# A change to a kernel

A Trainium2 kernel in raw Bass. Each change is traced through the code before it is run; then its result is given, and at the end why.

## The inputs

The reference program's inputs, by name, type and shape:

~~~text
x: float32 [8, 128, 512]
itok_B_2_6: int32 [8]
L0_cond_W_gate: float32 [1376, 512]
L0_cond_W_up: float32 [1376, 512]
L0_cond_W_down: float32 [512, 1376]
L0_cond_A_gate: float32 [1, 16, 16, 512]
L0_cond_B_gate: float32 [1, 16, 1376, 16]
L0_cond_A_up: float32 [1, 16, 16, 512]
L0_cond_B_up: float32 [1, 16, 1376, 16]
L0_cond_A_down: float32 [1, 16, 16, 1376]
L0_cond_B_down: float32 [1, 16, 512, 16]
L0_ffn_ln_w: float32 [512]
L0_ffn_gate_w: float32 [1792, 512]
L0_ffn_up_w: float32 [1792, 512]
L0_ffn_down_w: float32 [512, 1792]
~~~

## The kernel

This version passes the check below. Parts that the changes do not touch are left out, as marked.

~~~python
from contextlib import ExitStack
import concourse.bass as bass
from concourse import mybir
TOK, H, R, RANK, B = 1024, 512, 16, 16, 8
P = 128
KT = H // P
FC, FF = 11, 14
CH = 512
CR = 1376 - (FC - 1) * P
NC, NF = FC - 1, FF
G1, G2 = NC, NC + NF
S1, S2 = G1 - 2, G2 - 2
KS = 96
# ... lines 14 to 18 left out
KF = FF // 2
# ... lines 20 to 25 left out
PASSES = ((0, 0), (0, 1), (1, 0))
RING_C = (XT1, XT2, X22, XT3, XT4)
RING_F = (X11, XT1, XT2, X21, X22, XT3, XT4)
def build(nc, xT_in, idx_in, wsh_in, w0_in, wgu_in, wd_in, vs_in, vj_in, agu_in, bgu_in, ad_in, bd_in, lnw_in, out):
# ... lines 30 to 33 left out
    with ctx:
        def sb(name, shape, dt, where=ctx):
            return where.enter_context(nc.sbuf_tensor(name, shape, dt))
        def sem(name):
            return ctx.enter_context(nc.semaphore(name))
# ... lines 39 to 41 left out
        mask = sb("mask", [P, CH], f32)
        lnw = sb("lnw", [P, KT], f32)
        stat = sb("stat", [P, 2], f32)
        eps = sb("eps", [P, 1], f32)
        idx = sb("idx", [1, B], i32)
        xs = sb("xs", [P, 7, 2, 2, CH], f32r)
# ... lines 48 to 52 left out
        with ExitStack() as way:
            sb("skip_t", [P, 2, CH], f32, way)
            rt = sb("rt", [P, 2, CH], f32, way)
        with ExitStack() as way:
            xres = sb("xres", [P, 4, CH], f32, way)
        with ExitStack() as way:
            wsh_lo = sb("short_w_lo", [P, KT * 2 * 2 * P], f32r, way)
        mu = sb("mu", [P, 2, 2, CH], f32)
# ... lines 61 to 63 left out
        with ExitStack() as way:
# ... lines 65 to 67 left out
            tgu = sb("tgu", [P, 2, 2, CH], f32r, way)
            tneg = sb("tneg", [P, 2, CH], f32r, way)
# ... lines 70 to 79 left out
        with ExitStack() as way:
            sb("skip_0c", [P, TOK], f32, way)
            xa0 = sb("xa0", [P, KT, CH], f32, way)
            xa1 = sb("xa1", [P, KT, CH], f32, way)
            sb("skip_5", [P, TOK], f32, way)
            xsum_c = sb("xsum_c", [P, 4, 2, CH], f32, way)
# ... lines 86 to 88 left out
            agu_raw = sb("agu_raw", [P, B, 2, KT, RANK], f32, way)
        with ExitStack() as way:
            sb("skip_0", [P, 2, TOK], f32, way)
            xsum_f = sb("xsum_f", [P, 4, 2, CH], f32, way)
            sb("skip_6", [P, 3, TOK], f32, way)
            nx1 = sb("nx1", [P, KT, CH], f32, way)
            nx0 = sb("nx0", [P, KT, CH], f32, way)
            sqr = sb("sqr", [P, 2, CH], f32, way)
        with ExitStack() as way:
            sb("skip_11", [P, 11, TOK], f32, way)
            ad_raw = sb("ad_raw", [P, B, FC * RANK], f32, way)
        act = sb("act", [P, FF, TOK], f32)
        bank = [ctx.enter_context(nc.psum_tensor(f"bank{i}", [P, CH], f32)) for i in range(8)]
        A_BANK, B_BANK, G_BANK = [bank[0], bank[1]], [bank[2], bank[4]], [bank[5], bank[6]]
        L_BANK = bank[7]
        SHORT_BANK = [[bank[0], bank[5]], [bank[3], bank[1]]]
        UNIT_BANK = [(bank[3], bank[1]), (bank[6], bank[4]), (bank[2], bank[7]), (bank[6], bank[4])]
        Y_BANK = [[bank[0], bank[1], bank[2], bank[3]], [bank[4], bank[5], bank[6], bank[7]]]
        T_BANK = [bank[7], bank[6]]
        N_BANK = [bank[0], bank[3]]
        DA_BANK, DB_BANK, DG_BANK = [bank[3], bank[7]], [bank[0], bank[2]], [bank[5], bank[1]]
        xa, nx = [xa0, xa1], [nx0, nx1]
        raw, stk = [raw0, raw1], [stk0, stk1]
        wsh_raw = xsum_c[:, 0, :, :].rearrange("p a b -> p (a b)")[:, 0:2 * KT * CR].rearrange(
            "p (k g m) -> p k g m", g=2, k=KT)
        w0_flat = ws[:, 1, :, :, :].rearrange("p c s m -> p (c s m)")[:, 0:6 * 4 * P].rearrange("p (k s x) -> p k s x", k=3, s=2)
        w0_raw = wraw[:, :, :, :].rearrange("p a b n -> p (a b n)").rearrange("p (k x) -> p k x", k=KT)
        wsh = [part.rearrange("p (k g q m) -> p k g q m", k=KT, g=2, q=2)
               for part in (xs[:, XT3, :, :, :].rearrange("p s k n -> p (s k n)"), wsh_lo[:, :])]
        wsh_w = [part.rearrange("p k g q m -> p (k g) q m")[:, :, :, 0:CR] for part in wsh]
        raw_kg = wsh_raw.rearrange("p k g m -> p (k g) m").unsqueeze(2).to_broadcast([P, 2 * KT, 2, CR])
        def w0(s, k):
            return w0_flat[:, k, s, :] if k < 3 else w0_3[:, s, :]
        def w0_tile(s, k, g, i):
            return w0(s, k)[:, (2 * g + i) * P:(2 * g + i + 1) * P]
        def lora_a(s, b):
            at = CR + RANK * (b % 2)
            return wsh[s][:, :, :, b % 4 // 2, at:at + RANK].rearrange("p k g r -> p g k r")
        w10 = [[wdc[:, FC - 1, s, :] for s in range(2)]] + [[w10_more[:, i, s, :] for s in range(2)] for i in range(3)]
        vraw = wdr[:, :, :].rearrange("p a n -> p (a n)").rearrange("p (c m) -> p c m", m=256)
        jraw = wraw[:, :, :, :].rearrange("p a b n -> p (a b) n")
# ... lines 130 to 134 left out
        def act_at(f, t):
            return act[:, f, t * CH:(t + 1) * CH]
# ... lines 137 to 139 left out
        def slot_f(u, part):
            s = u % 14
            return xs[:, RING_F[s // 2], part, s % 2, :]
        DOWN = (("11", None, 0, DA_BANK), ("nt1", 3, None, DG_BANK), ("nt2", 1, None, DB_BANK), ("22", 2, None, DG_BANK),
                ("t3", 0, None, DB_BANK), ("21", None, 1, DA_BANK), ("t4", None, 2, DB_BANK))
        def down_op(i):
            name, k = DOWN[i // KF][0], i % KF
            return act_at(k + KF if name in ("21", "22") else k, 0 if name in ("11", "t3", "21") else 1)
        def down_w(i, part):
            form, j = DOWN[i // KF][1:3]
            return vs[:, i % KF, form, part, :] if j is None else ws[:, j % 2, i % KF, part, :]
        def xres_0(h):
            return act_at(KF + h, 1)
# ... lines 153 to 163 left out
        def a_bank(g):
            return (bank[7], bank[3])[g % 2] if g in (S1 + 2, S1 + 3) else A_BANK[g % 2]
# ... lines 166 to 170 left out
        s_idx, s_lnw, s_lnws, s_mask, s_warm = sem("idx_loaded"), sem("lnw_loaded"), sem("lnw_scaled"), sem("mask_made"), sem("warm_made")
# ... lines 172 to 174 left out
        s_x0_ld, s_x1_ld = [sem(f"x_half_0_loaded_{k}") for k in range(KT)], [sem(f"x_half_1_loaded_{k}") for k in range(2)]
        s_w0_ld, s_wsh_ld = [sem(f"first_w_loaded_{k}") for k in range(KT)], sem("short_w_loaded")
# ... lines 177 to 185 left out
        s_wsh_hi, s_wsh_lo, s_short = sem("short_w_hi"), sem("short_w_lo"), sem("short_projected")
# ... lines 187 to 208 left out
        s_ug, s_uu, s_us, s_um = sem("unit_gate"), sem("unit_up"), sem("unit_silu"), sem("unit_act")
        s_z, s_pre, s_res = sem("last_product"), sem("residual_with_copy"), sem("residual_added")
# ... lines 211 to 218 left out
        def _(sp):
# ... lines 220 to 243 left out
            for k in range(KT):
                sp.dma_start(xa0[:, k, :], xT_in[0, :, k, :]).then_inc(s_x0_ld[k], 16)
                sp.dma_start(w0_raw[:, k], w0_in[k]).then_inc(s_w0_ld[k], 16)
            sp.wait_ge(s_idx, 16)
            which = []
            for t in range(2):
                for b in range(4 * t, 4 * t + 4):
                    which.append(sp.value_load(idx[0:1, b:b + 1], min_val=0, max_val=R - 1))
                    sp.dma_start(agu_raw[:, b], agu_in[ds(which[b], 1)].rearrange(
                        "o p (g k r) -> (o p) g k r", g=2, k=KT)).then_inc(s_agu_ld[t], 16)
# ... lines 254 to 300 left out
            for j in range(3):
# ... lines 302 to 307 left out
                if j == 0:
                    sp.wait_ge(s_c22f, S2 // 2)
                    sp.wait_ge(s_c12f, S2 // 2)
                    for h in range(4):
                        sp.dma_start(xres[:, h, :], xT_in[1, :, h, :]).then_inc(s_xr_ld[h], 16)
# ... lines 313 to 315 left out
            for h in range(4):
                sp.dma_start(xres_0(h), xT_in[0, :, h, :]).then_inc(s_x0r_ld[h], 16)
            for h in range(4):
                sp.wait_ge(s_res, h + 1)
                sp.dma_start(out[1, :, h, :], xres[:, h, :]).then_inc(s_out[h], 16)
            for h in range(3):
                sp.wait_ge(s_res, h + 5)
                sp.dma_start(out[0, :, h, :], xres_0(h)).then_inc(s_out[h], 16)
            sp.wait_ge(s_res, 8)
            sp.dma_start(out[0, :, 3, 0:256], xres_0(3)[:, 0:256]).then_inc(s_out[3], 16)
# ... lines 326 to 329 left out
        def _(pool):
# ... lines 331 to 340 left out
            nc.gpsimd.memset(v32(tgu[KS:P, :, :, :]), 0.0).then_inc(s_pad, 1)
            nc.gpsimd.memset(v32(stk0[KS:P, :, :]), 0.0).then_inc(s_pad, 1)
            nc.gpsimd.memset(v32(stk1[KS:P, :, :]), 0.0).then_inc(s_pad, 1)
            nc.gpsimd.memset(v32(tneg[KS:P, :, :]), 0.0).then_inc(s_pad, 1)
# ... lines 345 to 347 left out
        def _(a):
# ... lines 349 to 365 left out
            def ca(j):
                a.wait_ge(s_q1, j + 1)
                if j >= 2:
                    a.wait_ge(s_c21[j % 2], j // 2)
                if j == 0:
                    a.wait_ge(s_us, 3)
                elif j == 1:
                    a.wait_ge(s_um, 4)
                elif j in (S1, S1 + 1):
                    a.wait_ge(s_ev, 3 if j == S1 else 5)
                elif j in (S1 + 2, S1 + 3):
                    a.wait_ge(s_save, j - S1 - 1)
                copy(B_BANK[j % 2][:, :], sqr[:, j % 2, :] if j in (S1 + 2, S1 + 3) else A_BANK[j % 2][:, :]).then_inc(s_ca, 1)
# ... lines 379 to 382 left out
            def cm(j):
                a.wait_ge(s_g, j + 1)
                if j == 0:
                    a.wait_ge(s_um, 3)
# ... lines 387 to 407 left out
                elif j >= 2:
                    a.wait_ge(s_c12f, j // 2)
                copy(mu[:, j % 2, 1, :], B_BANK[j % 2][:, :]).then_inc(s_cu, 1)
            def silu(out_ap, in_ap, scale=1.0):
                return nc.scalar.activation(out_ap, in_ap, ACT.Silu, scale=scale)
            def c11(j):
                a.wait_ge(s_q2, j + 1)
                silu(act_at(tiles_of(j)[0], 0), a_bank(j)[:, :]).then_inc(s_c11[0], 1)
            def c21(j):
                a.wait_ge(s_p4, j + 1)
                silu(act_at(tiles_of(j)[1], 0), B_BANK[0][:, :], -1.0).then_inc(s_c21[0], 1)
            def c12(j):
                a.wait_ge(s_c12, j + 1)
                part = act_at(tiles_of(j)[0], 1)
                silu(part, part).then_inc(s_s12, 1)
            def c22(j):
                part = act_at(tiles_of(j)[1], 1)
# ... lines 425 to 430 stand in the diff
                    a.wait_ge(s_raw_ld[c % 2], 16 * B * ((c + 1) // 2))
                    if c == 2:
# ... lines 433 to 440 stand in the diff
            def unit_silu(n):
                a.wait_ge(s_ug, n + 1)
                silu(unit_act(n), UNIT_BANK[n][0][:, :]).then_inc(s_us, 1)
            def t_hi(t):
                a.wait_ge(s_tm, 2 * t + 2)
                flat = tgu[:, t, :, :].rearrange("p g n -> p (g n)")
                raw = traw[32 * t:32 * t + 32, :, :].rearrange("p a n -> p (a n)")
                copy(flat[0:32, :], raw).then_inc(s_thi, 1)
                copy(flat[32:64, :], raw).then_inc(s_thi, 1)
            def t_neg():
                a.wait_ge(s_tlo, 1)
                copy(tneg[0:KS, :, :], v32(tgu[0:KS, 0, :, :]), -1.0).then_inc(s_tneg, 1)
            def short_silu(t):
                a.wait_ge(s_shl, t + 1)
                silu(act_at(10, t)[0:CR, :], SHORT_BANK[t][0][0:CR, :]).then_inc(s_shs, 1)
            def hi_wd(n):
                a.wait_ge(s_wd_ld[n % 2], 16 * (n // 2 + 1))
# ... lines 458 to 473 left out
            def act_c_ready(eng, u):
# ... lines 475 to 478 left out
                elif n < 2:
                    eng.wait_ge(s_um, 1 + 2 * t + n)
# ... lines 481 to 494 left out
            def hi_down(i):
                name, k = DOWN[i // KF][0], i % KF
# ... lines 497 to 504 left out
                copy(slot_f(i, 0), down_op(i)).then_inc(s_ahi, 1)
            def copy_q1():
                a.wait_ge(s_use, product_end(0))
                for i in range(2):
                    copy(DB_BANK[i][:, :], DA_BANK[i][:, :]).then_inc(s_dca, 1)
# ... lines 510 to 514 left out
            def copy_u2():
                a.wait_ge(s_use, product_end(2))
                a.wait_ge(s_vlo, KF)
                for i in range(2):
                    copy(du2[:, i, :], DB_BANK[i][:, :]).then_inc(s_dcu, 1)
# ... lines 520 to 530 left out
            def place_td(t):
                a.wait_ge(s_t, t + 1)
                for b in range(4):
                    first = t * CH + b * P
# ... lines 535 to 552 left out
                nc.scalar.activation(to, nx[t][:, h, :], ACT.Square).then_inc(s_sq, 1)
            def sum_hi(t):
                a.wait_ge(s_acc, 3 + 2 * t)
                copy(square_at(t, 0, 0), sqr[:, 0, :]).then_inc(s_sqhi, 1)
            def square_hi():
                a.wait_ge(s_ev, 8)
                nc.scalar.activation(square_at(1, 1, 0), nx1[:, 3, :], ACT.Square).then_inc(s_sqhi, 1)
            def rsqrt(t):
                a.wait_ge(s_nm, 1 + 2 * t)
                if t == 0:
                    a.wait_ge(s_warm, 3)
                    a.wait_ge(s_w10lo, 4)
                else:
                    a.wait_ge(s_nx, 4)
                nc.scalar.activation(rt[:, 1, :], N_BANK[t][:, :], ACT.Abs_reciprocal_sqrt, bias=eps[:, 0:1], scale=1.0 / H
                                     ).then_inc(s_rs, 1)
            def hi_x(ph, c, raw):
# ... lines 570 to 578 stand in the diff
                    copy(w0(0, k), w0_raw[:, k]).then_inc(s_w0hi, 1)
                a.wait_ge(s_x0_ld[k], 16)
# ... lines 581 to 587 stand in the diff
            for q in range(2):
                copy(wsh_w[0][:, :, q, :], raw_kg[:, :, q, :]).then_inc(s_wsh_hi, 1)
            a.wait_ge(s_agu_ld[0], 16 * 4)
            for b in range(4):
                hi_agu(b)
            a.wait_ge(s_x1_ld[0], 16)
            hi_x(0, X12, xa1[:, 0:2, :])
            a.wait_ge(s_x1_ld[1], 16)
            hi_x(0, X22, xa1[:, 2:4, :])
            stack_hi(0, 0)
            a.wait_ge(s_xsum[0], 1)
# ... lines 599 to 605 stand in the diff
            a.wait_ge(s_xsum[0], 2)
            hi_x(0, T_SLOT[1], xsum_c[:, 1])
            unit_silu(0)
            unit_silu(1)
            short_silu(0)
            a.wait_ge(s_raw0_ld[1], 16 * 4)
            stack_rows(0, 1, slice(0, 32))
# ... lines 613 to 619 stand in the diff
            stack_hi(1, 1)
            t_neg()
            unit_silu(2)
            unit_silu(3)
            short_silu(1)
            def last_block():
                a.wait_ge(s_xsum[0], 4)
# ... lines 627 to 633 stand in the diff
                    cm(j)
                    hi_down(1)
                    c21(j - 1)
                    c12(j - 1)
                elif j % 2 == 1:
                    c22(j - 1)
                    cm(j)
                    c12(j - 1)
                    c21(j - 1)
                else:
                    cm(j)
                if w_next(j) < last:
                    hi_a(w_of(w_next(j)))
                cu(j)
                if w_next(j) < last:
                    hi_b(w_of(w_next(j)))
                if S1 + 2 < j < S2 - 1 and j % 2 == 1:
                    hi_v((j - S1) // 2 - 1)
                if j % 2 == 0 and j != S1 + 2:
                    c11(j)
                if j == 0:
                    last_block()
                if j < S1 - 1:
# ... lines 657 to 663 stand in the diff
            for n in range(FC - 1):
                hi_wd(n)
                hi_ac(n)
                if n == 0:
                    cl(S1 - 1)
                elif n in (5, 7):
                    hi_a(G1 + (n - 5) // 2)
                elif n in (6, 8):
                    hi_b(G1 + (n - 6) // 2)
            for t in range(2):
                place_td(t)
            for v in range(4):
                hi_w10(v)
            hi_ac(10)
            for u in range(11, 18):
                hi_ac(u)
            nc.scalar.preload_act_table(ACT.Abs_reciprocal_sqrt)
# ... lines 681 to 705 left out
            ca(S1)
            rsqrt(1)
            ca(S1 + 1)
# ... lines 709 to 750 left out
            a.wait_ge(s_res, 9)
            nc.scalar.dma_start(out[0, :, 3, 256:CH], xres_0(3)[:, 256:CH]).then_inc(s_out[3], 16)
        @block.vector
        def _(v):
            def sub(out_ap, raw, part):
                return nc.vector.tensor_tensor(out_ap, raw, v32(part), ALU.subtract)
# ... lines 757 to 797 left out
            def c22_sum(j):
# ... lines 799 to 801 left out
                if j < S1:
                    v.wait_ge(s_cl, j + 1)
                    nc.vector.tensor_tensor(to, m5, B_BANK[j % 2][:, :], ALU.subtract).then_inc(s_b22, 1)
# ... lines 805 to 817 left out
                nc.vector.tensor_tensor(part, part, a_bank(j)[:, :], ALU.mult).then_inc(s_c11[1], 1)
            def c21(j):
                v.wait_ge(s_p4, j + 1)
                v.wait_ge(s_c21[0], j // 2 + 1)
                part = act_at(tiles_of(j)[1], 0)
                nc.vector.scalar_tensor_tensor(part, B_BANK[1][:, :], -1.0, part, ALU.mult, ALU.mult
                                               ).then_inc(s_c21[1], 1)
            def lo_x(ph, value, out_ap, raw, part):
                v.wait_ge(s_xhi[ph], value)
                sub(out_ap, raw, part).then_inc(s_xlo[ph], 1)
            def stack_lo(c, t):
                v.wait_ge(s_stkhi, 4 * c + 2 * t + 2)
                part = (slice(2 * t, 2 * t + 2), slice(0, CHUNK[c]))
                sub(stk[c % 2][32:64, part[0], part[1]], raw[c % 2][0:32, part[0], part[1]],
                    stk[c % 2][0:32, part[0], part[1]]).then_inc(s_stklo, 1)
            def unit_mul(n):
                v.wait_ge(s_us, n + 1)
# ... lines 835 to 843 stand in the diff
            def t_lo(t):
                v.wait_ge(s_thi, 2 * t + 2)
                v.wait_ge(s_tm, 2 * t + 2)
                flat = tgu[:, t, :, :].rearrange("p g n -> p (g n)")
                sub(flat[64:KS, :], traw[32 * t:32 * t + 32, :, :].rearrange("p a n -> p (a n)"), flat[32 * t:32 * t + 32, :]).then_inc(s_tlo, 1)
            def short_act(t):
                v.wait_ge(s_shs, t + 1)
                part = act_at(10, t)[0:CR, :]
                nc.vector.tensor_tensor(part, part, SHORT_BANK[t][1][0:CR, :], ALU.mult).then_inc(s_shm, 1)
            def lo_wd(n):
                v.wait_ge(s_wdhi, n + 1)
                sub(wdc[:, n, 1, :], wdr[:, n % 2, :], wdc[:, n, 0, :]).then_inc(s_wdlo, 1)
            def sums_v(k):
                v.wait_ge(s_v_ld, 16 * (k + 1))
                for q, (to, more) in enumerate(((3, 0), (0, 1), (1, 3), (2, 1))):
                    if q >= 1:
                        v.wait_ge(s_vsum, 4 * k + q)
# ... lines 861 to 870 left out
            def down_sum(name, k):
                b11, t, b21, b22 = act_at(k, 0), act_at(k, 1), act_at(k + KF, 0), act_at(k + KF, 1)
                if name == "nt1":
                    v.wait_ge(s_c11[1], S1 // 2 + k + 1)
                    v.wait_ge(s_c12f, S1 // 2 + k + 1)
                    ins = nc.vector.tensor_tensor(t, b11, t, ALU.subtract)
                elif name == "nt2":
# ... lines 878 to 880 left out
                    ins = nc.vector.scalar_tensor_tensor(t, t, -1.0, b22, ALU.mult, ALU.subtract)
                elif name == "t3":
# ... lines 883 to 885 left out
                    ins = nc.vector.scalar_tensor_tensor(b11, t, -1.0, b11, ALU.mult, ALU.subtract)
                else:
# ... lines 888 to 890 left out
                    ins = nc.vector.scalar_tensor_tensor(t, t, -1.0, b21, ALU.mult, ALU.subtract)
                ins.then_inc(s_dsum, 1)
            def lo_down(i):
                name, k = DOWN[i // KF][0], i % KF
# ... lines 895 to 897 left out
                sub(slot_f(i, 1), down_op(i), slot_f(i, 0)).then_inc(s_alo, 1)
# ... lines 899 to 951 left out
            def x_sum(ph, i):
                x0, x1, s = (xa0, xa1, xsum_c) if ph == 0 else (nx0, nx1, xsum_f)
                if i == 0:
                    nc.vector.tensor_tensor(s[:, 0], x0[:, 0:2, :], x1[:, 0:2, :], ALU.subtract).then_inc(s_xsum[ph], 1)
                else:
                    v.wait_ge(s_xsum[ph], min(i, 2))
                    half = (x1[:, 2:4, :], x0[:, 0:2, :], x0[:, 2:4, :])[i - 1]
                    nc.vector.scalar_tensor_tensor(s[:, i], s[:, min(i - 1, 1)], -1.0, half, ALU.mult, ALU.subtract
# ... lines 960 to 968 left out
            for g in range(2):
                cols = slice(256 * g, 256 * g + 256)
                v.wait_ge(s_w0_ld[0], 16)
                nc.vector.tensor_copy(w0(0, 0)[:, cols], w0_raw[:, 0, cols]).then_inc(s_w0hi0, 1)
            for g in range(2):
                cols = slice(256 * g, 256 * g + 256)
                v.wait_ge(s_w0hi0, g + 1)
                sub(w0(1, 0)[:, cols], w0_raw[:, 0, cols], w0(0, 0)[:, cols]).then_inc(s_w0lo, 1)
            for k in range(KT):
# ... lines 978 to 990 left out
            nc.vector.tensor_copy(mask[96:P, 256:CH], mask[32:64, 256:CH]).then_inc(s_maskr, 1)
# ... lines 992 to 1113 left out
            lo_t(1, 0)
            c11(S1 + 1)
            x_sum(1, 2)
            lo_t(1, 1)
            lo_t(1, 2)
            x_sum(1, 3)
            c12(S1)
            c12_begin(S1 + 1)
            lo_t(1, 3)
            c22_sum(S1)
            c22_sum(S1 + 1)
            c12_end(S1 + 1)
            c11(S1 + 3)
            for j in range(S1 + 2, S2):
                group(j, S1, S2)
            c22_sum(S2 - 1)
            def with_copy(h, ready, kept, op):
                v.wait_ge(s_xr_ld[h], 16)
                v.wait_ge(ready, h % 2 + 1)
                nc.vector.tensor_tensor(xres[:, h, :], xres[:, h, :], kept[:, h % 2, :], op).then_inc(s_pre, 1)
            def residual(h, product, bank_of, op, second, cols=slice(0, CH)):
# ... lines 1135 to 1141 stand in the diff
                    v.wait_ge(s_pre, h + 1)
                part = (xres_0(h) if second else xres[:, h, :])[:, cols]
                nc.vector.tensor_tensor(part, part, bank_of[h % 2][:, cols], op).then_inc(s_res, 1)
            for i in range(2, 7 * KF):
                p, k = i // KF, i % KF
                if i % KF == 0 and p == 4:
                    for h in range(4):
                        with_copy(h, *((s_dcu, du2, ALU.add) if h < 2 else (s_dcm, dm5, ALU.subtract)))
                elif i % KF == 0 and p == 5:
                    for h in range(2):
                        residual(h, 3, DG_BANK, ALU.add, False)
                elif i % KF == 0 and p == 6:
                    for h in range(2, 4):
                        residual(h, 4, DB_BANK, ALU.subtract, False)
                if p in (2, 4, 6) and k == 0:
                    down_sum(("nt2", "t3", "t4")[p // 2 - 1], 0)
                if p in J_AT:
                    lo_j(KF * J_AT.index(p) + k)
                if p in (2, 4, 6) and k + 1 < KF:
                    down_sum(("nt2", "t3", "t4")[p // 2 - 1], k + 1)
                lo_down(i)
                if i == 3:
                    c22_act(S2 - 1)
                elif i == 4:
                    c21(S2 - 1)
                elif i == 5:
                    lo_v(KF - 2)
                elif i == KF - 1:
                    down_sum("nt1", KF - 1)
                elif i == 2 * KF - 1:
                    sums_v(KF - 1)
                    lo_v(KF - 1)
            for h in range(2):
                residual(h, 5, DA_BANK, ALU.add, True)
            residual(2, 6, DB_BANK, ALU.subtract, True)
            for q in range(2):
                residual(3, 6, DB_BANK, ALU.subtract, True, slice(q * 256, q * 256 + 256))
        @block.tensor
        def _(pe):
            mm = nc.tensor.matmul
            def product(z, j, w, c, start, ks=range(2)):
                for k in ks:
                    for s, r in PASSES:
                        ins = mm(z[:, :], w_slot(j)[:, w, s, k * P:(k + 1) * P], xs[:, c, r, k, :],
                                 start=(start and k == 0 and s == 0 and r == 0), stop=(k == 1 and s == 1),
                                 skip_group_check=True)
                return ins
            def lora(z, c, cols, g, t, neg=False, alone=False):
                t_op = tneg[:, g, :] if neg else tgu[:, t, g, :]
                m = cols.stop - cols.start
                for q in range(2):
                    half = slice(256 * q, 256 * q + 256)
                    ins = mm(z[0:m, half], stk[c % 2][:, 2 * t + q, cols], t_op[:, half],
                             start=(alone and q == 0), stop=(q == 1), skip_group_check=True)
                return ins
            def group_lora(z, j, i, t, neg=False, alone=False):
                first = 256 * (j % 2) + P * i
                return lora(z, 1 + j // 2, slice(first, first + P), j % 2, t, neg, alone)
            def q1(j):
# ... lines 1201 to 1215 left out
                if j == S1 + 1:
                    sum_squares(1, 0)
                    product(a_bank(j), j, W11, X11, True, range(1))
                    sum_squares(1, 1)
                    product(a_bank(j), j, W11, X11, True, range(1, 2)).then_inc(s_q1, 1)
                else:
                    product(a_bank(j), j, W11, X11, True).then_inc(s_q1, 1)
            def g_prod(j):
                pe.wait_ge(s_wblo, w_of(j) - 1)
                if j in (0, S1):
                    pe.wait_ge(s_xlo[j // S1], (XC, XF)[j // S1]["t1"])
                if j == 0:
                    pe.wait_ge(s_shm, 1)
                elif j == 1:
                    pe.wait_ge(s_us, 4)
                elif j in (S1, S1 + 1):
                    pe.wait_ge(s_c11[j - S1], S1 // 2 + 1)
                if j >= 2:
                    pe.wait_ge(s_c12, j - 1)
                product(g_bank(j), j, WS1, XT1, True).then_inc(s_g, 1)
            def p4(j):
                pe.wait_ge(s_b22, j + 1)
                if j in (0, S1):
                    pe.wait_ge(s_xlo[j // S1], (XC, XF)[j // S1]["t4"])
                ins = product(B_BANK[j % 2], j, W22, XT4, False)
                if j < S1:
                    ins = group_lora(B_BANK[j % 2], j, 1, 0, neg=True)
                ins.then_inc(s_p4, 1)
            def p6(j):
                pe.wait_ge(s_ca, j + 1)
                if j in (0, S1):
                    pe.wait_ge(s_xlo[j // S1], (XC, XF)[j // S1]["t2"])
                product(B_BANK[j % 2], j, WS2, XT2, False).then_inc(s_p6, 1)
            def q2(j):
# ... lines 1250 to 1253 left out
                ins = product(a_bank(j), j, W12, X21, False)
                if j >= S1:
                    ins.then_inc(s_q2, 1)
            def p3(j):
# ... lines 1258 to 1260 left out
                else:
                    pe.wait_ge(s_cm, j + 1)
                ins = product(G_BANK[j % 2], j, WS4, X22, j in (S1, S1 + 1))
                if j >= S1:
                    ins.then_inc(s_p3, 1)
            def group_loras(j):
                pe.wait_ge(s_stklo, 2 * (1 + j // 2) + 2)
                group_lora(A_BANK[j % 2], j, 0, 0).then_inc(s_q2, 1)
                group_lora(G_BANK[j % 2], j, 0, 1).then_inc(s_p3, 1)
                if j == 0:
                    pe.wait_ge(s_tneg, 1)
                group_lora(L_BANK, j, 1, 1).then_inc(s_l22, 1)
            def p7(j):
                pe.wait_ge(s_cu, j + 1)
                if j in (0, S1):
                    pe.wait_ge(s_xlo[j // S1], (XC, XF)[j // S1]["t3"])
                product(B_BANK[j % 2], j, WS3, XT3, False).then_inc(s_p7, 1)
# ... lines 1278 to 1290 stand in the diff
                if j not in (S1 + 2, S1 + 3):
                    q2(j)
                p3(j)
                if j < S1:
                    group_loras(j)
                p7(j)
            def x_op(k, t, part):
                return xs[:, ((X11, X12), (X21, X22))[k // 2][t], part, k % 2, :]
            def unit_lora(n, g):
                i, t = UNITS[n]
                first = 256 + 256 * g + P * i
                return lora(UNIT_BANK[n][g], 0, slice(first, first + P), g, t)
            pe.wait_ge(s_warm, 1)
            for i in range(WARM):
                mm(B_BANK[i % 2][:, :].rearrange("p (k n) -> p k n", k=KT), ones[:, :],
                   ones[:, :].unsqueeze(1).to_broadcast([P, KT, P]), start=True, stop=True)
            for i in range(WARM_HALF):
                mm(B_BANK[i % 2][:, 0:256].rearrange("p (k n) -> p k n", k=2), ones[:, :],
                   ones[:, :].unsqueeze(1).to_broadcast([P, 2, P]), start=True, stop=True)
            def first_units():
                for k in range(KT):
                    if k >= 1:
                        pe.wait_ge(s_w0hi, k)
                    pe.wait_ge(s_xhi[0], k + 1)
                    for s, r in ((0, 0), (1, 0), (0, 1)):
                        if r == 1:
                            pe.wait_ge(s_xlo[0], k + 1)
                        for g in range(2):
                            if k == 0 and r == 0:
                                pe.wait_ge((s_w0hi0, s_w0lo)[s], g + 1)
                            elif s == 1 and g == 0:
                                pe.wait_ge(s_w0lo, k + 2)
                            for i in range(2):
                                mm(UNIT_BANK[i][g][:, :], w0_tile(s, k, g, i), x_op(k, 0, r),
                                   start=(k == 0 and s == 0 and r == 0), stop=(k == KT - 1 and r == 1), skip_group_check=True)
            def conv_0(n, g):
                for k in range(KT):
                    if k % 2 == 0:
                        pe.wait_ge(s_xlo[0], XC["12"] + k // 2)
                    for s, r in PASSES:
# ... lines 1331 to 1347 stand in the diff
                for n in range(2 * t, 2 * t + 2):
                    unit_lora(n, 0).then_inc(s_ug, 1)
                    unit_lora(n, 1).then_inc(s_uu, 1)
                for g in range(2):
                    ins = lora(SHORT_BANK[t][g], 0, slice(g * P, g * P + P), g, t)
                ins.then_inc(s_shl, 1)
            first_units()
            pe.wait_ge(s_wsh_lo, 2)
            pe.wait_ge(s_agu_lo, 4)
            short(0)
            conv_0(2, 0)
            conv_0(2, 1)
            pe.wait_ge(s_pad, 4)
            first_loras(0)
            pe.wait_ge(s_agu_lo, B)
            short(1)
            pe.wait_ge(s_us, 2)
            pe.wait_ge(s_um, 2)
# ... lines 1366 to 1370 left out
            def down(z, wd, x, h, start):
                for s, r in PASSES:
                    ins = mm(z[:, :], wd[:, s, h * P:(h + 1) * P], x[r],
                             start=(start and s == 0 and r == 0), stop=False, skip_group_check=True)
                return ins
            def main_c(t, n, heads=range(4)):
                u = 11 * t + n
                for h in heads:
                    ins = down(Y_BANK[t][h], wdc[:, n, :, :], (slot_c(u, 0), slot_c(u, 1)), h, n == 0)
                return ins
            def t_c(t):
                for n in range(FC):
                    for b in range(4):
                        tokens, col = slice(b * P, (b + 1) * P), RANK * (b % 2)
                        ins = mm(T_BANK[t][32 * b:32 * b + 32, tokens], ad[:, 2 * t + b // 2, n, col:col + 2 * RANK],
                                 act_at(ORDER_C[n], t)[:, tokens], start=(n == 0), stop=(n == FC - 1), skip_group_check=True)
                return ins
            def last_c(t, h):
                for q in range(2):
                    half = slice(256 * q, 256 * q + 256)
                    for s, r in PASSES:
                        ins = mm(Y_BANK[t][h][:, half], w10[2 * t + q][s][:, h * P:(h + 1) * P], slot_c(11 * t + 10, r)[:, half],
                                 start=False, stop=(s == 1), skip_group_check=True)
                return ins
            def sum_squares(t, i):
                pe.wait_ge(s_sqlo, t + i + 1)
                for r in range(2):
                    ins = mm(N_BANK[t][:, :], ones[:, :], square_at(t, i, r),
                             start=(i == 0 and r == 0), stop=(i == t and r == 1), skip_group_check=True)
                ins.then_inc(s_nm, 1)
# ... lines 1401 to 1403 left out
            for n in range(10):
# ... lines 1405 to 1407 left out
                if n == 0:
                    p4(S1 - 1)
                if n == 3:
# ... lines 1411 to 1415 left out
                    pe.wait_ge(s_um, 4)
# ... lines 1417 to 1427 left out
            for n in range(7):
                pe.wait_ge(s_alo, 11 + n + 1)
                ins = main_c(1, n)
                if n == 0:
                    ins.then_inc(s_use, 1)
                elif n in (3, 6):
                    ins.then_inc(s_wx, 1)
# ... lines 1435 to 1449 left out
            close(3)
            q1(S1)
            q1(S1 + 1)
            q2(S1)
            q2(S1 + 1)
            q1(S1 + 2)
            q1(S1 + 3)
            q2(S1 + 2)
            q2(S1 + 3)
            for j in range(S1, S1 + 2):
                p3(j)
            for j in range(S1, S1 + 2):
                g_prod(j)
            for j in range(S1, S1 + 2):
                p6(j)
            for j in range(S1, S1 + 2):
# ... lines 1466 to 1476 stand in the diff
            for i in range(7 * KF):
                p, k = i // KF, i % KF
                if i % KF == 0:
                    if p == 0:
                        pe.wait_ge(s_c11[0], S1 // 2 + 2)
                        pe.wait_ge(s_c11[1], S1 // 2 + 2)
                    elif p == 1:
                        pe.wait_ge(s_c12, S2 - 1)
                        pe.wait_ge(s_c11[1], S2 // 2)
                    elif p == 2:
                        pe.wait_ge(s_dca, 2)
                    elif p == 3:
                        pe.wait_ge(s_dcm, 2)
                    elif p == 4:
                        pe.wait_ge(s_dcu, 2)
                    elif p == 5:
                        pe.wait_ge(s_dca, 2)
                    elif p == 6:
                        pe.wait_ge(s_res, 4)
                pe.wait_ge(s_alo, 22 + i + 1)
                if p in (0, 5, 6):
                    pe.wait_ge(s_jlo, KF * (0, 5, 6).index(p) + k + 1)
                elif p == 1:
                    pe.wait_ge(s_vlo, V_ORDER.index(k) + 1)
                if i < 7 * KF - 3:
                    ins = down_item(i)
# ... lines 1503 to 1511 stand in the diff
    import concourse.bacc as bacc
    from concourse.bass_utils import run_bass_kernel_spmd
    def arr(name):
        return np.asarray(inputs[name])
    def pad_rows(w, rows):
        return np.concatenate([w, np.zeros((rows - w.shape[0],) + w.shape[1:], w.dtype)], 0)
    def pairs(w, apart):
        t = w.reshape(2 * apart, P, 2, 256 // P, P).transpose(0, 2, 4, 3, 1).reshape(2 * apart, 2, P, 256)
        return np.stack([np.stack([t[i + apart, 0], t[i, 0], t[i, 1], t[i + apart, 1]], 1).reshape(P, 4 * 256)
                         for i in range(apart)])
    def groups(gate, up, apart):
        return np.stack([pairs(gate, apart), pairs(up, apart)], 1).reshape(2 * apart, P, 4 * 256)
    seq_b = [(0, 10), (1, 10)] + [(g, p + 5 * i) for p in range(5) for g in range(2) for i in range(2)]
    x = arr("x").reshape(TOK, H)
    wg, wu = arr("L0_cond_W_gate"), arr("L0_cond_W_up")
    short = np.stack([wg[NC * P:], wu[NC * P:]])
# ... lines 1528 to 1535 left out
    feeds = {
        "xT_in": x.T.reshape(KT, P, 2, CH).transpose(2, 1, 0, 3),
        "idx_in": arr("itok_B_2_6").reshape(1, B),
        "wsh_in": short.reshape(2, CR, KT, P).transpose(3, 2, 0, 1),
        "w0_in": np.stack([[w[f * P:f * P + P] for f in (0, NC // 2)] for w in (wg, wu)]).reshape(
            2, 2, P, KT, P).transpose(3, 4, 0, 1, 2).reshape(KT, P, 4 * P),
# ... lines 1542 to 1546 left out
        "agu_in": a_gu.reshape(2, R, RANK, KT, P).transpose(1, 4, 0, 3, 2).reshape(R, P, 2 * KT * RANK),
# ... lines 1548 to 1550 left out
        "lnw_in": arr("L0_ffn_ln_w").reshape(KT, P).T,
# ... lines 1552 to 1556 left out
    out = nc.dram_tensor("out", (2, P, KT, CH), mybir.dt.float32, kind="ExternalOutput").ap()
# ... lines 1558 to 1560 left out
~~~

## The check

Each version is built for the chip and then run in the instruction-level simulator with its race detector on. The run must end, and the outputs must be finite and agree with the reference within bounds. A version can fail by a data race, a semaphore race, a deadlock, NaN or inf, wrong values, a read of memory that it has not written, or a refusal by the build. The simulator fills memory that was never written with NaN and refuses most reads of bytes that still belong to an earlier tile.

## Change 1, to the kernel above

~~~diff
--- before.py
+++ after.py
@@ -425,6 +425,10 @@
                 a.wait_ge(s_b22, j + 1)
                 silu(part, part, 1.0 if j < S1 else -1.0).then_inc(s_s22, 1)
             def stack_hi(c, t):
+                stack_ready(c, t)
+                stack_rows(c, t, slice(0, 32))
+                stack_rows(c, t, slice(64, KS))
+            def stack_ready(c, t):
                 if c == 0:
                     a.wait_ge(s_raw0_ld[t], 16 * 4)
                 elif t == 0:
@@ -433,8 +437,6 @@
                         a.wait_ge(s_uu, 4)
                     elif c >= 3:
                         a.wait_ge(s_p4, 2 * c - 4)
-                stack_rows(c, t, slice(0, 32))
-                stack_rows(c, t, slice(64, KS))
             def stack_rows(c, t, rows):
                 part = (slice(2 * t, 2 * t + 2), slice(0, CHUNK[c]))
                 copy(stk[c % 2][rows, part[0], part[1]], raw[c % 2][0:32, part[0], part[1]]).then_inc(s_stkhi, 1)
@@ -570,9 +572,9 @@
                 copy(xs[:, c, 0, :, :], raw).then_inc(s_xhi[ph], 1)
             def hi_agu(b):
                 copy(lora_a(0, b), agu_raw[:, b]).then_inc(s_agu_hi, 1)
-            nc.scalar.dma_start(idx[:, :], idx_in[:, :]).then_inc(s_idx, 16)
             a.wait_ge(s_warm, 2)
             silu(stat[:, 1:2], stat[:, 0:1]).then_inc(s_table, 1)
+            nc.scalar.dma_start(idx[:, :], idx_in[:, :]).then_inc(s_idx, 16)
             for k in range(KT):
                 if k >= 1:
                     a.wait_ge(s_w0_ld[k], 16)
@@ -581,7 +583,7 @@
                 copy(xs[:, (X11, X21)[k // 2], 0, k % 2, :], xa0[:, k, :]).then_inc(s_xhi[0], 1)
                 if k == 0:
                     nc.scalar.dma_start(wsh_raw, wsh_in).then_inc(s_wsh_ld, 16)
-                if k == 2:
+                if k == 3:
                     for i in range(2):
                         nc.scalar.dma_start(xa1[:, 2 * i:2 * i + 2, :], xT_in[1, :, 2 * i:2 * i + 2, :]).then_inc(s_x1_ld[i], 16)
             a.wait_ge(s_wsh_ld, 16)
@@ -599,7 +601,7 @@
             hi_x(0, T_SLOT[0], xsum_c[:, 0])
             hi_a(2)
             t_hi(0)
-            a.wait_ge(s_short, 1)
+            a.wait_ge(s_short, 2)
             a.wait_ge(s_agu_ld[1], 16 * 4)
             for b in range(4, B):
                 hi_agu(b)
@@ -613,7 +615,7 @@
             stack_rows(0, 1, slice(64, KS))
             stack_hi(1, 0)
             hi_b(2)
-            a.wait_ge(s_short, 2)
+            a.wait_ge(s_short, 4)
             a.wait_ge(s_xsum[0], 3)
             hi_x(0, T_SLOT[2], xsum_c[:, 2])
             t_hi(1)
@@ -627,7 +629,8 @@
                 a.wait_ge(s_uu, 4)
                 hi_x(0, XT4, xsum_c[:, 3])
             def group(j, last):
-                ca(j)
+                if j != 1:
+                    ca(j)
                 if j == S2 - 1:
                     c22(j - 1)
                     hi_down(0)
@@ -657,7 +660,12 @@
                     cl(j)
             for j in range(S1):
                 group(j, S1)
-                if j < 6:
+                if j == 0:
+                    stack_ready(2, 0)
+                    stack_rows(2, 0, slice(0, 32))
+                    ca(1)
+                    stack_rows(2, 0, slice(64, KS))
+                elif j < 6:
                     stack_hi(j // 2 + 2, j % 2)
                 elif j == 6:
                     place_ad()
@@ -835,9 +843,9 @@
                 v.wait_ge(s_uu, n + 1)
                 nc.vector.tensor_tensor(unit_act(n), unit_act(n), UNIT_BANK[n][1][:, :], ALU.mult).then_inc(s_um, 1)
             def t_mask(t):
-                v.wait_ge(s_short, t + 1)
                 more = mask[96:P, 256:CH].unsqueeze(1).to_broadcast([32, 2, 256])
                 for g in range(2):
+                    v.wait_ge(s_short, 2 * t + g + 1)
                     nc.vector.tensor_tensor(traw[32 * t:32 * t + 32, 2 * g:2 * g + 2, :],
                                             SHORT_BANK[t][g][96:P, :].rearrange("p (q n) -> p q n", q=2), more, ALU.mult
                                             ).then_inc(s_tm, 1)
@@ -1135,7 +1143,7 @@
                 if product < 6:
                     v.wait_ge(s_use, product_end(product))
                 else:
-                    v.wait_ge(s_z, h - 1)
+                    v.wait_ge(s_z, h - 1 + cols.start // 256)
                 if second:
                     v.wait_ge(s_x0r_ld[h], 16)
                 else:
@@ -1278,13 +1286,17 @@
             def group(j):
                 if j not in (S1 + 2, S1 + 3):
                     q1(j)
-                g_prod(j)
-                if j == 1:
-                    p6(1)
-                    p4(0)
-                else:
-                    if j == S1 + 2:
-                        p4(S1)
+                if j != S1 + 3:
+                    g_prod(j)
+                if j in (1, S1 + 3):
+                    p6(j)
+                    p4(j - 1)
+                elif j == S1 + 2:
+                    p4(S1)
+                    p4(S1 + 1)
+                    g_prod(S1 + 3)
+                    p6(j)
+                else:
                     if j > 0:
                         p4(j - 1)
                     p6(j)
@@ -1331,17 +1343,17 @@
                         mm(UNIT_BANK[n][g][:, :], w0_tile(s, k, g, UNITS[n][0]), x_op(k, 1, r),
                            start=(k == 0 and s == 0 and r == 0), stop=(k == KT - 1 and s == 1), skip_group_check=True)
             def short(t):
-                for k in range(KT):
-                    for g in range(2):
-                        if t == 1 and k == 0:
-                            pe.wait_ge((s_us, s_um)[g], 1)
+                for g in range(2):
+                    if t == 1:
+                        pe.wait_ge((s_us, s_um)[g], 1)
+                    for k in range(KT):
                         for s, r in PASSES:
                             for q in range(2):
                                 half = slice(256 * q, 256 * q + 256)
                                 ins = mm(SHORT_BANK[t][g][:, half], wsh[s][:, k, g, q, :], x_op(k, t, r)[:, half],
                                          start=(k == 0 and s == 0 and r == 0 and q == 0), stop=(k == KT - 1 and s == 1 and q == 1),
                                          skip_group_check=True)
-                ins.then_inc(s_short, 1)
+                    ins.then_inc(s_short, 1)
             def first_loras(t):
                 pe.wait_ge(s_tlo, t + 1)
                 pe.wait_ge(s_stklo, t + 1)
@@ -1466,11 +1478,11 @@
                 p7(j)
             for j in range(S1 + 2, S2):
                 group(j)
-            def down_item(i, tiles=range(2)):
+            def down_item(i, tiles=range(2), cols=slice(0, CH)):
                 p, k = i // KF, i % KF
                 for h in tiles:
                     for s, r in PASSES:
-                        ins = mm(DOWN[p][3][h][:, :], down_w(i, s)[:, h * P:(h + 1) * P], slot_f(i, r),
+                        ins = mm(DOWN[p][3][h][:, cols], down_w(i, s)[:, h * P:(h + 1) * P], slot_f(i, r)[:, cols],
                                  start=(p < 2 and k == 0 and s == 0 and r == 0), stop=(k == KF - 1 and s == 1),
                                  skip_group_check=True)
                 return ins
@@ -1503,9 +1515,12 @@
                     ins.then_inc(s_use, 1)
                 if i == 1:
                     p4(S2 - 1)
-            for h in range(2):
+            for i in range(7 * KF - 3, 7 * KF):
+                ins = down_item(i, range(1))
+            ins.then_inc(s_z, 1)
+            for q in range(2):
                 for i in range(7 * KF - 3, 7 * KF):
-                    ins = down_item(i, range(h, h + 1))
+                    ins = down_item(i, range(1, 2), slice(256 * q, 256 * q + 256))
                 ins.then_inc(s_z, 1)
 def kernel(**inputs):
     import numpy as np
~~~

### Trace

1. Hunks in order.
- Act `stack_hi` is split into `stack_ready` and `stack_rows`.
- The `idx` DMA moves behind the table-warming `silu`.
- The `xa1` loads move from k=2 to k=3.
- Act waits on `s_short` change from 1 to 2 and from 2 to 4.
- `group` skips `ca(1)`, which now sits between the two `stack_rows(2, 0, ...)` calls.
- `t_mask` waits 2t+g+1.
- `residual` waits `s_z` at h-1+cols.start//256.
- PE `group` moves `g_prod(S1+3)` and swaps p6/p4 for j=S1+3.
- `short` loops g outermost and increments per g.
- `down_item` gains `cols`.
- The tail splits tile 1 into two column halves of one bank, with three `s_z` increments.

2. `stack_hi(c, t)` keeps its order: the waits first, then rows 0:32, then rows 64:96. `stack_ready` holds the same waits as before (`s_raw0_ld`, `s_raw_ld`, `s_uu` 4, `s_p4` 2c-4). Four `s_stkhi` increments per c remain, so `stack_lo` at 4c+2t+2 still counts both row blocks.

3. Could moving the `idx` DMA starve SP? SP waits `s_idx` 16. The Act instructions now in front wait only `s_warm` 2, whose producer does not depend on idx in any printed line. `xa1` at k=3 is still issued before Act's first `s_x1_ld` wait, and k=3 itself waits only on xa0 and w0 loads issued by SP. Both moves only cost time.

4. `short(0)`: g=0 runs k=0..3 into bank0 and gives `s_short`=1; g=1 runs into bank5 and gives 2. In each bank the only start is k=0, s=0, r=0, q=0. It clears the bits of the whole 2 KiB bank, so q=1 overwrites on its first write and adds later, as the Trainium skill's PSUM page states for `first_mm`. `short(1)` uses bank3 behind `s_us` 1 and bank1 behind `s_um` 1, which are the readers of `UNIT_BANK[0]`. Values 3 and 4 follow.

5. Readers of `s_short`. `t_mask(0)` g=0 waits 1 and reads bank0 while PE may write bank5; g=1 waits 2 and reads bank5. `t_mask(1)` waits 3 for bank3 and 4 for bank1. Bank and writer never coincide there. Act's `hi_agu(4..7)` overwrites columns of `wsh[0]` read by both g of `short(0)`, and its wait is now 2, the end of both. `hi_x(0, T_SLOT[2], ...)` waits 4, the end of `short(1)`. Any further `s_short` wait would be in lines left out.

6. `ca(1)` between the halves of chunk 2: does it need anything later on Act? It waits `s_q1` 2 and `s_um` 4. PE reaches q1(1) after group(0), whose `group_loras(0)` needs `s_stklo` 4, meaning chunks 0 and 1 only. So rows 64:96 of chunk 2 are not in that chain. p6(1) waits `s_ca` 2, now met sooner. Group(1) omits the call, so `s_ca` still counts once per j. In the fine phase j is never 1. Chunk 2, t=0 writes stk[0] slices 0:2, whose t=0 readers finished before `s_uu` 4.

7. PE groups with S1=8. Group(10) is now g_prod(10), p4(8), p4(9), g_prod(11), p6(10), p3(10), p7(10). g_prod(11) waits `s_c12` 10, given by the vector's `c12_end(S1 + 1)`, which stands before the vector's group loop. That count also closes the old contents of bank6, since c12(9) consumed p3(9). p3(11) accumulates into G_BANK[1], so g_prod(11) has to be in bank6. The `s_wblo` 12 producer is in omitted lines. Act's group(10) cannot be what first loads weights of j=11, because q1(11) precedes g_prod(10), on which cm(10) waits.

8. Group(11) is now p6(11), p4(10), p3(11), p7(11). p6(11) waits `s_ca` 12. ca(11) follows cm(10) and cu(10) on Act and waits `s_c21[1]` 5, which is behind p4(9), already issued. p4(10) waits `s_b22` 11, behind p7(10). p6(11) writes bank4 and p4(10) bank2. Does any later user rely on p6(11) implying p4(10)? Act waits `s_p4` 11 in c21(10) before cu(11), so the printed path is covered. No cycle is visible.

9. The tail. Product 6 uses `DB_BANK` = bank0, bank2, and KF=7, so the last three items are 46, 47, 48. The first loop, tile 0, writes bank0 and sets `s_z`=1. Then q=0 writes bank2[:, 0:256] and sets 2, and q=1 writes bank2[:, 256:512] and sets 3. start is false (p=6), so no bits are cleared, and each half adds its own items. Numerically this is the same sum. Moving operand `slot_f(i, r)[:, cols]` and output both have 256 columns.

10. Vector tail: `residual(2, ...)` waits h-1 = 1 and reads bank0. `residual(3, ..., slice(0, 256))` waits 3-1+0 = 2 and reads `bank_of[1]` = bank2[:, 0:256]. `residual(3, ..., slice(256, 512))` waits 3 and reads the other half. The values match the increments and the bytes are disjoint.

11. Are disjoint bytes enough? After `s_z`=2 PE immediately issues nine more 256-column matmuls into bank2, all 128 partitions. Nothing makes PE wait for the vector. The vector is released by that same increment to read bank2, all four quadrants. The PSUM page says a TensorE write and a VectorE read of one bank × quadrant at once raise `PSUM_COLLISION`, even at disjoint columns, and that guarding must be by bank. Formerly both reads waited for 2, the end of tile 1, with no PE write left.

12. Could timing hide it? Nine matmuls of 256 columns take about 0.9 µs warm in isolation. `residual(2)` was released a comparable burst earlier, and one 512-column fp32 tensor_tensor from PSUM is about 0.7 µs, so the vector is free, or nearly so, at `s_z`=2. The `s_x0r_ld[3]` load was issued well before. The read therefore falls inside the q=1 burst, and no semaphore orders it otherwise.

13. Weighing: counts, slots and the reordered groups hold on the printed lines. The fault is the read of bank2's first half while PE accumulates in its second half. It is unordered on every schedule, and a bank-aware race check should stop there. Remaining doubt is whether the checker treats disjoint columns of one bank as a conflict; if it did not, the values would agree. The forecast is a PSUM bank conflict at the tail.

Verdict before the run: it fails with a data race (chance of passing: 32 in 100).

### Result

The version failed with a data race.

~~~text
PsumBankConflict: PSUM bank conflict (core 0): DVE READ(bank2) and the earlier PE WRITE(bank2) both use PSUM bank 2, partitions 0-31, and nothing orders them: the earlier instruction is PE instruction #1901 and engine DVE is only synchronized with PE instructions through #1892.
Prior Instruction I-5109 :  PE Matmult out=[dt.float32@bank2_set+256:[[512, 128], [1, 256]]] in=[dt.float32r@xs_set+2304:[[14336, 128], [1, 256]], dt.float32r@ws_set+3456:[[7168, 128], [1, 128]]] start_tensor_calc=False stop_tensor_calc=True tile_size=(128, 128) tile_position=(0, 0)  update:S[last_product]++1
Current Instruction I-2792 : DVE TensorTensor wait:S[xres_0_loaded_3]>=16 out=[dt.float32@act_set+10752:[[14336, 128], [1, 256]]] in=[dt.float32@act_set+10752:[[14336, 128], [1, 256]], dt.float32@bank2_set:[[512, 128], [1, 256]]] op=AluOpType.subtract  update:S[residual_added]++1
~~~

## Trying a fix

Step 11 found this: PE #1901 ends the half `bank2_set+256`, nine matmuls past #1892, the last that DVE waits for before reading `bank2_set`. PE must hold the second half until that read completes: `s_res` 8, from 4 + 2 + 1 + 1 residuals. This keeps the early release.

~~~diff
--- before.py
+++ after.py
@@ -1520,4 +1520,6 @@
             ins.then_inc(s_z, 1)
             for q in range(2):
+                if q == 1:
+                    pe.wait_ge(s_res, 8)
                 for i in range(7 * KF - 3, 7 * KF):
                     ins = down_item(i, range(1, 2), slice(256 * q, 256 * q + 256))
~~~

The first-half read needs only `s_z` 2 and the `xres_0(3)` load, neither of which depends on the later matmuls, so the new wait closes no cycle. The read then precedes all writes of the second half, and `s_z` 3 orders the last read. The risk is a miscount of `s_res` or an earlier fault not yet shown; the reported instructions stand at the very tail, which makes the latter unlikely. Chance of passing: 93 in 100.

The patched version passed the check.

The pass bears out the cause; the patched version was not run on a chip. The patch cures the fault: `s_res` 8 completes the first-half read before PE writes the second half. It gives up the overlap of those nine matmuls with the read, while the column halves and three `s_z` increments stay. No other printed place shows the slip, since `short` uses a separate bank for each g. The other hunks passed together; none was tested alone.

## Why change 1 failed

The deciding rule comes from the Trainium skill's PSUM page: a TensorE write and a VectorE read in one bank × quadrant must be ordered, whatever columns they touch. Before the change, the single increment that ended tile 1 stood behind PE's last write to that bank and released both reads.

A chip would be exposed too (not run): the page gives status 1004 and mostly wrong data for colliding reads when the accesses overlap in time.

The trace in hindsight. The forecast was right, and step 11 decided it. Step 12 is loose in its number: "about 0.9 µs". By the isolated warm formula it is 9 × (256/2.4 + 2.5), about 0.98 µs; the overlap it infers is an estimate that no run shows, and the finding does not need it. Step 7's "`s_wblo` 12" rests on `w_of`, which is left out, and its bank6 for `g_prod(11)` is inferred, since `g_bank` is left out too. Its argument from `q1(11)` shows only that the `W11` weights of j=11 are loaded; `g_prod(11)` reads `WS1` behind `s_wblo`, and the lines that load those weights are left out. The result settles step 13's doubt: the checker does count disjoint columns of one bank as a conflict. The patched version keeps the reordered groups of steps 7 and 8 and passes, so the check found no fault in them.

To carry over. When a matmul output is split by columns so that VectorE can start early, check that PE has no further write to that bank and quadrant after the releasing increment, unless that write waits for the read; disjoint columns in one bank are not enough.
